# A change to a kernel

A Trainium2 kernel in raw Bass. Each change is traced through the code before it is run; then its result is given, and at the end why.

## The inputs

From the reference program:

~~~python
kernel_name = 'mk_seq_preln_d1_jaxref_r4_4c0f5b'
~~~

The reference program's inputs, by name, type and shape:

~~~text
L0_attn_x: float32 [2, 4096, 256]
L0_attn_Wq: float32 [256, 256]
L0_attn_Wk: float32 [256, 256]
L0_attn_Wv: float32 [256, 256]
L0_attn_Wo: float32 [256, 256]
L0_attn_Wf1: float32 [256, 16]
L0_attn_Wf2: float32 [16, 256]
L0_attn_Wg1: float32 [256, 16]
L0_attn_Wg2: float32 [16, 256]
L0_attn_norm_weight: float32 [256]
L0_ffn_w_q: float32 [256, 2048]
L0_ffn_bn_gamma: float32 [2048]
L0_ffn_bn_beta: float32 [2048]
L0_ffn_keys: float32 [8, 64, 2, 128]
L0_ffn_down_embed: float32 [4096, 256]
L0_ffn_up_embed: float32 [4096, 256]
~~~

## The kernel

This version passes the check below. Parts that the changes do not touch are left out, as marked.

~~~python
import concourse.bass as bass
from concourse import mybir
from contextlib import ExitStack
BATCH, SEQ, E = 2, 4096, 256
HEADS, D = 16, 16
P = 128
TOKENS = BATCH * SEQ
EG = E // P
TILE = 512
SUB = TILE // P
STEPS = SEQ // TILE
LN_EPS = 1e-5
FH, KD, TOPK, KEYS = 8, 128, 8, 64
QG = 2 * FH
QC = QG * KD
SIMS = QG * KEYS
EHI, ELO = 128, 32
CAND = 20
PAIRS = P // 2
NQ = 4
CP = PAIRS // NQ
DUP = 16
AG = P // 16
ROUTE = EHI + ELO + PAIRS + 2 + CAND
XSCALE = 1024.0
PSCALE = 16384.0
GSCALE = 2.0 ** -24
SIM_STEPS = 14
ROUNDER = 1.5 * 2.0 ** 23
SMALLEST = 2.0 ** -100
SUBTILES = TOKENS // P
f32 = mybir.dt.float32
f16 = mybir.dt.float16
bf16 = mybir.dt.bfloat16
u32 = mybir.dt.uint32
ALU = mybir.AluOpType
ACT = mybir.ActivationFunctionType
AX = mybir.AxisListType
PP_STEPS = 13
QUAD = 32
# ... lines 41 to 48 stand in the diff
NVD = 4
def inner(ap, n):
    if len(ap.shape) == 2:
        return ap.rearrange("p (a o) -> p a o", o=1).broadcast_to([ap.shape[0], ap.shape[1], n])
    return ap.rearrange("p a (b o) -> p a b o", o=1).broadcast_to([*ap.shape, n])
def pairs(eng, dst, a, b):
    eng.tensor_tensor(dst[:, :, 0:8], inner(a[:, :, 0], 8), b[:, :, 0:8], ALU.add)
    eng.tensor_tensor(dst[:, :, 8:12], inner(a[:, :, 1], 4), b[:, :, 0:4], ALU.add)
    for r in (2, 3):
        eng.tensor_tensor(dst[:, :, 8 + 2 * r:10 + 2 * r], inner(a[:, :, r], 2), b[:, :, 0:2], ALU.add)
    eng.tensor_tensor(dst[:, :, 16:20], a[:, :, 4:8], inner(b[:, :, 0], 4), ALU.add)
def attention(nc, x, wq, wk, wv, wo, wf1, wf2, wg1, wg2, norm_w, c_ident, c_sel, c_red, c_bm, down, x1_dram, x2t_dram, v_dram,
              cacc, ident, stage, down_mx):
    x_v = x.rearrange("b (ts p) e -> b p ts e", p=P)
    x1_v = x1_dram.rearrange("(b ts p) e -> b p ts e", b=BATCH, p=P)
    x2t_v = x2t_dram.rearrange("m p k t -> p m k t")
    with ExitStack() as ctx:
        def sb(name, shape, dt=f32):
            return ctx.enter_context(nc.sbuf_tensor(name, shape, dt))
        def ps(name, shape):
            return ctx.enter_context(nc.psum_tensor(name, shape, f32))
        def sem(name):
# ... lines 71 to 77 stand in the diff
        w_v = sb("w_v", [P, EG, E])
        w_o = sb("w_o", [P, EG, E])
        w_low = sb("w_low", [P, EG, 48])
        w_up = sb("w_up", [48, E])
        w_all = (w_v, w_low, w_q, w_k)
        w_parts = [sb(f"w_parts{k}", [P, 2, EG, w.shape[2]], f16) for k, w in enumerate(w_all)]
        w_mx = sb("w_mx", [P, 4])
        w_mx4 = sb("w_mx4", [4, 4])
        w_e4 = sb("w_e4", [4, 1], u32)
        w_diag = sb("w_diag", [4, 8])
        ones4 = sb("ones4", [4, P])
        w_scl = sb("w_scl", [P, 8])
        nw = sb("nw", [P, EG])
        eps = sb("eps", [P, 1])
        mhalf = sb("mhalf", [P, SUB])
        x_in = sb("x_in", [P, SUB, E])
        x_res = sb("x_res", [P, SUB, E])
        less = sb("less", [P, SUB])
        shift = sb("lshift", [P, SUB])
        var = sb("lvar", [P, SUB])
        veps = sb("veps", [P, SUB])
        rstd = sb("rstd", [P, SUB])
        nmr = sb("nmr", [P, SUB])
        xn = sb("xn", [P, SUB, E])
        xt = sb("xt", [P, 2, EG, TILE], f16)
        low = sb("low", [48, TILE])
        q_s = [sb(f"q_s{b}", [P, EG, TILE]) for b in range(BATCH)]
        k_s = [sb(f"k_s{b}", [P, EG, TILE]) for b in range(BATCH)]
        f_s = [sb(f"f_s{b}", [P, EG, TILE]) for b in range(BATCH)]
        g_s = [sb(f"g_s{b}", [P, EG, TILE]) for b in range(BATCH)]
        v_f = sb("v_f", [P, EG, TILE])
        v_r = sb("v_r", [P, EG, TILE])
        v_p = sb("v_p", [P, 3, EG, TILE], bf16)
        v_s = [sb(f"v_s{b}", [3 * QUAD, 4, EG, TILE], bf16) for b in range(BATCH)]
        kv = sb("kv", [P, 2, TILE])
        state = sb("state", [P, NS, TILE])
        prod = sb("prod", [P, NPROD, TILE])
        v_d = sb("v_d", [P, NVD, TILE])
        kv_p = sb("kv_p", [P, 2, TILE])
        carry = [sb(f"carry{b}", [P, UNITS]) for b in range(BATCH)]
# ... lines 118 to 128 left out
        vb = [ps(f"vb{i}", [P, TILE]) for i in range(2)]
        o_ps = ps("o_ps", [P, TILE])
# ... lines 131 to 159 left out
        s_prod = sem("s_prod")
        s_red = sem("s_red")
        s_og = sem("s_og")
# ... lines 163 to 187 left out
        CARRIES = UNITS // 4
        STACKED = 12 * 16
        WLOADS = 13
        def none_before(n):
            return isinstance(n, int) and n == 0
# ... lines 193 to 196 left out
        AWAYS = [u for u in range(UNITS) if away(u)]
# ... lines 198 to 206 left out
        def _(sp):
            for dst, src in ((ident[:], c_ident), (sel_f[:], c_sel), (red[:].rearrange("p a b -> p (a b)"), c_red),
                             (bm[:], c_bm)):
                sp.dma_start(dst, src).then_inc(s_wload, 16)
            for dst, src in ((w_q, wq), (w_k, wk), (w_v, wv), (w_o, wo)):
# ... lines 212 to 218 left out
            def load_in(n, it, b):
                if not none_before(n):
                    sp.wait_ge(s_xn, n)
                sp.dma_start(x_in[:], x_v[b, :, bass.ds(it * SUB, SUB), :]).then_inc(s_xin, 16)
            def load_res(n, it, b):
                if not none_before(n):
# ... lines 225 to 230 left out
            def stack(n, b):
# ... lines 232 to 234 left out
                for q in range(4):
                    for part in range(3):
                        sp.dma_start(v_s[b][part * QUAD:(part + 1) * QUAD, q],
                                     v_p[q * QUAD:(q + 1) * QUAD, part]).then_inc(s_vs, 16)
# ... lines 239 to 241 left out
            def spread_values(n, b, a):
                g, dv = AWAYS[a] // D, AWAYS[a] % D
                if a >= NVD or not none_before(n):
# ... lines 245 to 247 left out
                rows = v_dram[b, g, dv // 4 * QUAD:(dv // 4 + 1) * QUAD, :].rearrange("(h o i) t -> h o i t", o=1, i=4)
                sp.dma_start(v_d[:, a % NVD, :], rows[:, :, dv % 4, :].broadcast_to([P // D, D, TILE])).then_inc(
# ... lines 250 to 257 left out
            def during(n, it, b, tail, head, later):
                for u in range(UNITS):
# ... lines 260 to 267 left out
                    if u == 30 and tail:
                        store(n - 1, it - 1 + b, 1 - b)
                    if away(u):
# ... lines 271 to 273 left out
                        elif head:
# ... lines 275 to 282 left out
            sp.wait_ge(s_x2st, 32 * STEPS)
            sp.wait_ge(s_down, 16)
        @block.gpsimd
        def _(pool):
            nc.gpsimd.memset(w_low[:], 0.0).then_inc(s_const, 1)
            nc.gpsimd.memset(mhalf[:], -0.5)
            nc.gpsimd.memset(eps[:], LN_EPS)
            nc.gpsimd.memset(ones4[:], 1.0)
            for b in range(BATCH):
                nc.gpsimd.memset(carry[b][:], 0.0)
            nc.gpsimd.memset(cacc[:], 0.0)
            nc.gpsimd.memset(x2[:, :, E:E + 1], 1.0)
            pool.drain().then_inc(s_const, 1)
            def head_rstd(n):
                pool.wait_ge(s_var, n + 1)
                nc.gpsimd.tensor_tensor(rstd[:], veps[:], mhalf[:], ALU.pow).then_inc(s_rstd, 1)
            def tail_rstd(n):
                pool.wait_ge(s_var2, n + 1)
                nc.gpsimd.tensor_tensor(rstd2[:], veps2[:], mhalf[:], ALU.pow).then_inc(s_rstd2, 1)
            def third_part(n, g):
                pool.wait_ge(s_v2, n * EG + g + 1)
                i = nc.gpsimd.tensor_tensor(v_p[:, 2, g, :], v_r[:, g, :], v_p[:, 1, g, :], ALU.subtract)
                if g == EG - 1:
                    i.then_inc(s_vsplit, 1)
            def away_kv(n, it, b, u):
                a = aways(u)
                pool.wait_ge(s_vd[a % NVD], ((it * 2 + b) * (NW // NVD) + a // NVD + 1) * 16)
                if a >= 2 or not none_before(n):
                    m, v = (n, AWAYS[a - 2]) if a >= 2 else (n - 1, AWAYS[a - 2])
                    pool.wait_ge(s_scan, m * UNITS + v + 1)
                nc.gpsimd.tensor_tensor(kv_p[:, a % 2, :], v_d[:, a % NVD, :], k_s[b][:, u // D, :], ALU.mult).then_inc(s_kvp, 1)
            def heavy(n, it, b, tail, head):
                pool.wait_ge(s_ppfree, n * PP_STEPS + 9)
                away_kv(n, it, b, AWAYS[0])
# ... lines 317 to 323 stand in the diff
                        away_kv(n, it, b, u + 3)
                    if head and u == 0:
                        head_rstd(n + 1)
                    if head and u in (18, 19):
                        third_part(n + 1, u - 18)
                    if tail and u == 20:
                        tail_rstd(n - 1)
            head_rstd(0)
            for g in range(EG):
                third_part(0, g)
            def body(it, first, last):
                heavy(it * 2, it, 0, not first, True)
                heavy(it * 2 + 1, it, 1, True, not last)
            passes(pool, body)
            tail_rstd(2 * STEPS - 1)
        @block.scalar
        def _(act):
            def evac(n, b, step, out, func, scale=1.0):
                act.wait_ge(s_ppfull, n * PP_STEPS + step + 1)
                nc.scalar.activation(out, pp[(b * PP_STEPS + step) % 2][0:out.shape[0], :], func,
                                     scale=scale).then_inc(s_ppfree, 1)
            def head_stats(n):
                if not none_before(n):
                    act.wait_ge(s_ppfull, (n - 1) * PP_STEPS + 2)
                    act.wait_ge(s_nmr, n)
                act.wait_ge(s_xin, n * 16 + 16)
                for s in range(SUB):
                    i = nc.scalar.activation(xn[:, s, :], x_in[:, s, :], ACT.Copy, scale=-1.0 / E, accum_out=less[:, s:s + 1])
                i.then_inc(s_less, 1)
                act.wait_ge(s_less, n + 1)
                nc.scalar.activation(shift[:], less[:], ACT.Copy, scale=E ** -0.5).then_inc(s_shift, 1)
                act.wait_ge(s_shift, n + 1)
                for s in range(SUB):
                    i = nc.scalar.activation(xn[:, s, :], x_in[:, s, :], ACT.Square, bias=shift[:, s:s + 1], scale=E ** -0.5,
# ... lines 358 to 361 left out
            def tail_stats(n):
                if not none_before(n):
# ... lines 364 to 401 left out
            def values(n, b):
                if not none_before(n):
# ... lines 404 to 426 left out
            def forget(n, b, g):
                if not (none_before(n) and g == 0):
                    act.wait_ge(s_scan, n * UNITS + g * D)
                nc.scalar.activation(fb[:], f_s[b][:, g, :], ACT.Copy).then_inc(s_fb, 1)
            def tail_sq(n, g):
                act.wait_ge(s_og, n * EG + g + 1)
# ... lines 433 to 439 left out
            def tail_x2t(n):
                if not none_before(n):
# ... lines 442 to 447 left out
            def during(n, b, tail, head, ahead):
                if head:
                    head_norm(n + 1)
                if tail:
# ... lines 452 to 454 left out
                if tail:
# ... lines 456 to 464 left out
                if tail:
# ... lines 466 to 472 left out
                if tail:
# ... lines 474 to 476 left out
                if tail:
# ... lines 478 to 509 left out
        def _(dve):
# ... lines 511 to 513 left out
            for c in range(EG):
                nc.vector.tensor_scalar(w_o[:, c, :], w_o[:, c, :], nw[:, c:c + 1], None, ALU.mult)
            for k, w in enumerate(w_all):
                i = nc.vector.tensor_reduce(w_mx[:, k:k + 1], w[:].rearrange("p c n -> p (c n)"), AX.X, ALU.max,
                                            apply_absolute_value=True)
            i.then_inc(s_wm, 1)
            def weight_scales():
                dve.wait_ge(s_wm, 2)
                nc.vector.tensor_reduce(w_mx4[:, 0:1], pp[0][0:4, 0:P], AX.X, ALU.max)
                dve.drain()
                nc.vector.tensor_scalar(w_mx4[:, 1:2], w_mx4[:, 0:1], SMALLEST, None, ALU.max)
                dve.drain()
                nc.vector.tensor_scalar(w_e4[:], w_mx4[:, 1:2].bitcast(u32), 0x7F800000, None, ALU.bitwise_and)
                dve.drain()
                nc.vector.tensor_scalar(w_mx4[:, 2:3].bitcast(u32), w_e4[:], -1.0, float((2 * 127 + 13) << 23),
                                        ALU.mult, ALU.add)
                nc.vector.tensor_scalar(w_mx4[:, 3:4].bitcast(u32), w_e4[:], float(13 << 23), None, ALU.subtract)
                dve.drain()
                nc.vector.tensor_scalar(w_diag[:, 0:4], ident[0:4, 0:4], w_mx4[:, 2:3], None, ALU.mult)
                nc.vector.tensor_scalar(w_diag[:, 4:8], ident[0:4, 0:4], w_mx4[:, 3:4], 1.0 / XSCALE, ALU.mult, ALU.mult)
                dve.drain().then_inc(s_wm, 1)
                dve.wait_ge(s_wm, 4)
                nc.vector.tensor_copy(w_scl[:], pp[1][:, 0:8])
                dve.drain().then_inc(s_ws, 1)
                for k, w in enumerate(w_all):
                    dve.wait_ge(s_wh, k + 1)
                    nc.vector.scalar_tensor_tensor(w_parts[k][:, 1], w[:], w_scl[:, k:k + 1], w_parts[k][:, 0],
                                                   ALU.mult, ALU.subtract)
                dve.drain().then_inc(s_step, 1)
            def head_low(n, b, c):
                dve.wait_ge(s_ppfree, n * PP_STEPS + c + 1)
                nc.vector.scalar_tensor_tensor(xt[:, 1, c, :], pp[(b * PP_STEPS + c) % 2][:], XSCALE, xt[:, 0, c, :],
                                               ALU.mult, ALU.subtract).then_inc(s_xl, 1)
            def head_rest(n, b, g):
                dve.wait_ge(s_ppfree, n * PP_STEPS + 3 + g)
# ... lines 549 to 555 stand in the diff
            def tail_ogn(n, g):
                if g == 0:
                    dve.wait_ge(s_rms, n + 1)
                ts = slice(g * TILE, (g + 1) * TILE)
                nc.vector.tensor_tensor(og[:, ts], pm[:, g, :], og[:, ts], ALU.mult).then_inc(s_ogn, 1)
            def tail_x1(n, half):
                if half == 0:
                    dve.wait_ge(s_attn, n + 1)
                    dve.wait_ge(s_xres, n * 16 + 16)
                    if not none_before(n):
                        dve.wait_ge(s_x1st, n * 16)
                ss = slice(2 * half, 2 * half + 2)
                i = nc.vector.tensor_tensor(x1[:, ss, :].rearrange("p s e -> p (s e)"), pm[:, half, :],
                                            x_res[:, ss, :].rearrange("p s e -> p (s e)"), ALU.add)
                if half == 1:
                    i.then_inc(s_x1, 1)
            def tail_low(n, c):
                if c == 0:
                    dve.wait_ge(s_x2h, n + 1)
                i = nc.vector.scalar_tensor_tensor(x2t[:, :, EG + c, :], pm[:, c, :].rearrange("p (s t) -> p s t", t=P), XSCALE,
                                                   x2t[:, :, c, :], ALU.mult, ALU.subtract)
                if c == EG - 1:
                    i.then_inc(s_x2t, 1)
            def tail_cacc(n):
                dve.wait_ge(s_cov, n + 1)
                for c in range(EG):
                    i = nc.vector.tensor_tensor(cacc[:, c, c * P:], pm[:, c, c * P:E + 1], cacc[:, c, c * P:], ALU.add)
                i.then_inc(s_cacc, 1)
            def kv_mult(n, b, u):
                w = u - aways(u)
                dve.wait_ge(s_vb, kept(n, u) + 1)
                if w >= 2 or not none_before(n):
                    m, v = (n, [v for v in range(u) if not away(v)][-2]) if w >= 2 else (
                        n - 1, [v for v in range(UNITS) if not away(v)][w - 2])
                    dve.wait_ge(s_scan, m * UNITS + v + 1)
                nc.vector.tensor_tensor(kv[:, w % 2, :], vb[w % 2][:], k_s[b][:, u // D, :], ALU.mult).then_inc(s_kv, 1)
            def scan(n, b, u):
# ... lines 593 to 598 left out
                if u % D == 0:
                    dve.wait_ge(s_fb, n * EG + u // D + 1)
                if u >= NS or not none_before(n):
                    dve.wait_ge(s_prod, n * UNITS + u - NS + 1)
# ... lines 603 to 605 left out
            def save_carry(n, b, j):
                dve.wait_ge(s_scan, n * UNITS + 4 * j + 4)
# ... lines 608 to 610 left out
            def heavy(n, b, tail, head, cov):
                dve.wait_ge(s_ppfree, n * PP_STEPS + 11)
                kv_mult(n, b, 0)
                for u in range(UNITS):
                    if u + 1 < UNITS and not away(u + 1):
# ... lines 616 to 619 left out
                    if tail and u == 4:
# ... lines 621 to 627 left out
                    if tail and u in (9, 10):
                        tail_ogn(n - 1, u - 9)
                    if tail and u in (16, 17):
# ... lines 631 to 633 left out
                    if tail and u in (28, 29):
# ... lines 635 to 661 left out
        def _(pe):
# ... lines 663 to 665 left out
            nc.tensor.transpose(pp[0][0:4, 0:P], w_mx[:], ident[:]).then_inc(s_wm, 1)
# ... lines 667 to 669 left out
            def pp_bank(n, b, step):
                if step >= 2 or not none_before(n):
                    pe.wait_ge(s_ppfree, n * PP_STEPS + step - 1)
                return pp[(b * PP_STEPS + step) % 2]
            def head(n, b, step, halves=(0, 1)):
                bank = pp_bank(n, b, step) if 0 in halves else pp[(b * PP_STEPS + step) % 2]
                if step < 2:
                    pe.wait_ge(s_xn, n + 1)
                    for s in range(SUB):
                        i = nc.tensor.transpose(bank[:, s * P:(s + 1) * P], xn[:, s, step * P:(step + 1) * P], ident[:])
                elif step < 9:
                    if step in (4, 5) and 0 in halves:
                        pe.wait_ge(s_vr, n * EG + step - 3)
                    if step == 2 and 0 in halves:
                        pe.wait_ge(s_xl, n * EG + EG)
                        if none_before(n):
# ... lines 686 to 701 left out
                    i.then_inc(s_ppfull, 1)
            def tail_ms(n, g):
                pe.wait_ge(s_sq, n * EG + g + 1)
                if g == 0 and not none_before(n):
                    pe.wait_ge(s_cacc, n)
                i = nc.tensor.matmul(pm[:, g, :], bm[:], sq[:, g * TILE:(g + 1) * TILE], start=True, stop=True)
                if g == EG - 1:
                    i.then_inc(s_ms, 1)
            def tail_wo(n, s):
                if s == 0:
                    pe.wait_ge(s_ogn, n * EG + EG)
                pmv = pm[:].rearrange("p c (s e) -> p (c s) e", e=E)
                for g in range(EG):
                    i = nc.tensor.matmul(pmv[:, s, :], og[:, g * TILE + s * P:g * TILE + (s + 1) * P], w_o[:, g, :],
                                         start=g == 0, stop=g == EG - 1)
                if s == SUB - 1:
                    i.then_inc(s_attn, 1)
            def tail_x2t(n, c):
                if c == 0:
                    pe.wait_ge(s_x2, n + 1)
                for s in range(SUB):
                    i = nc.tensor.transpose(pm[:, c, s * P:(s + 1) * P], x2[:, s, c * P:(c + 1) * P], ident[:])
                i.then_inc(s_x2tp, 1)
            def tail_cov(n, c, half):
                if c == 0 and half == 0:
                    pe.wait_ge(s_x2t, n + 1)
                for s in (2 * half, 2 * half + 1):
                    i = nc.tensor.matmul(pm[:, c, c * P:E + 1], x2[:, s, c * P:(c + 1) * P], x2[:, s, c * P:E + 1],
                                         start=s == 0, stop=s == SUB - 1)
                if c == EG - 1 and half == 1:
                    i.then_inc(s_cov, 1)
            def spread(n, b, u):
                if u - aways(u) >= 2 or not none_before(n):
# ... lines 735 to 758 stand in the diff
                        if u in (6, 7):
                            tail_ms(n - 1, u - 6)
                        if 13 <= u < 13 + SUB:
                            tail_wo(n - 1, u - 13)
                        if u in (26, 27):
                            tail_x2t(n - 1, u - 26)
                    if head_next:
                        if u in (4, 5):
                            head(n + 1, 1 - b, u - 4)
                        if 8 <= u < 12:
                            head(n + 1, 1 - b, 2 + (u - 8) // 2, ((u - 8) % 2,))
                        if u in (13, 15):
                            head(n + 1, 1 - b, 4, ((u - 13) // 2,))
                        if 18 <= u < 25:
                            head(n + 1, 1 - b, 5 + (u - 18) // 2, ((u - 18) % 2,))
                        if u == 27:
                            head(n + 1, 1 - b, 8, (1,))
                        if u >= 28:
                            head(n + 1, 1 - b, 9 + u - 28)
            for step in range(PP_STEPS):
                head(0, 0, step)
            def body(it, first, last):
                heavy(it * 2, 0, not first, True, not first)
# ... lines 782 to 796 stand in the diff
                for half in range(2):
                    tail_cov(n, c, half)
def fold(nc, fw_q, gamma, beta, keys, up, c_route, cacc, stage, down_mx, res):
    m_w, m_c, ones_c, ident, down_t, up_s, iota, iotav, iotac, fold_f, sides, scl = res
    with ExitStack() as ctx:
        def sb(name, shape, dt=f32):
            return ctx.enter_context(nc.sbuf_tensor(name, shape, dt))
        def ps(name, shape):
            return ctx.enter_context(nc.psum_tensor(name, shape, f32))
        def sem(name):
            return ctx.enter_context(nc.semaphore(name))
        fq = sb("fq", [P, EG, QC])
        kn = sb("kn", [KEYS, FH, 2, KD])
        kt = sb("kt", [P, QG, KEYS])
        kts = sb("kts", [P, QG, KEYS])
        wt = sb("wt", [P, QG, E])
        yw = sb("yw", [P, 2, E])
        gam = sb("gam", [P, QG])
        bet = sb("bet", [P, QG])
        mcol = sb("mcol", [P, EG])
        mrow = sb("mrow", [1, E])
        cc = sb("cc", [P, EG, E + 1])
        var = sb("var", [P, QG])
        mean = sb("mean", [P, QG])
        mh = sb("mh", [P, QG])
        s_bn = sb("s_bn", [P, QG])
        cst = sb("cst", [P, QG])
        cst3 = sb("cst3", [P, QG, 3])
        mf = sb("mf", [P, EG, SIMS])
        cf = sb("cf", [3, SIMS])
        cr = sb("cr", [3, SIMS])
        cb = sb("cb", [3, SIMS], bf16)
        c1 = sb("c1", [3, SIMS], bf16)
        c2 = sb("c2", [3, SIMS], bf16)
# ... lines 831 to 837 left out
        turn = [ps(f"ft{i}", [P, 512]) for i in range(3)]
# ... lines 839 to 848 left out
        s_dl = sem("f_dl")
# ... lines 850 to 866 left out
        NDT = EG * ELO // 4
# ... lines 868 to 870 left out
        def _(sp):
            sp.dma_start(fq[:], fw_q.rearrange("(c p) n -> p c n", p=P)).then_inc(s_ld, 16)
# ... lines 873 to 876 left out
            sp.wait_ge(s_de, NDT)
            sp.dma_start(stage[:], up.rearrange("(p l) c -> p l c", l=ELO)).then_inc(s_up, 16)
        @block.gpsimd
        def _(pool):
# ... lines 881 to 885 left out
        def _(act):
            act.wait_ge(s_ds, 1)
            for j in range(NDT):
                act.wait_ge(s_de, j + 1)
                c, l4 = j % EG, j // EG
                nc.scalar.activation(down_t[:, 0, c, l4 * 4:l4 * 4 + 4, :].rearrange("p a b -> p (a b)"),
                                     turn[j % 3][:], ACT.Copy, scale=scl[:, 0:1]).then_inc(s_dh, 1)
# ... lines 893 to 914 left out
            nc.scalar.activation(m_w[:, 0], mf[:], ACT.Copy, scale=scl[:, 2:3]).then_inc(s_mh, 1)
# ... lines 916 to 918 left out
        def _(pe):
            step = [0]
            def take(i):
                i.then_inc(s_pe, 1)
                step[0] += 1
            def free():
                if 2 <= step[0] < BY_ACT + 2:
                    pe.wait_ge(s_ea, step[0] - 1)
                elif step[0] >= 2:
                    pe.wait_ge(s_ev, step[0] - 1 - BY_ACT)
                return bank[step[0] % 2]
            def largest(k):
                pe.wait_ge(s_mx, k + 1)
                nc.tensor.transpose(ps_mx[0:1, 0:P], mx[:, 2:3], ident[:]).then_inc(s_mt, 1)
                pe.wait_ge(s_sc, k + 1)
                nc.tensor.matmul(ps_mx[:, 256:258], onesr[:], mx1[:, 2:4], start=True, stop=True).then_inc(s_bc, 1)
            for j in range(NDT):
# ... lines 936 to 938 left out
                if j >= 3:
                    pe.wait_ge(s_dl, j - 2)
                for i in range(4):
                    last = nc.tensor.transpose(turn[j % 3][:, i * P:(i + 1) * P],
                                               stage[:, l4 * 4 + i, c * P:(c + 1) * P], ident[:])
                last.then_inc(s_de, 1)
            pe.wait_ge(s_ld, 16 * LOADS)
            for j in range(NKEYT):
                b = free()
                for i in range(8):
                    g = j * 8 + i
                    last = nc.tensor.transpose(b[:, i * KEYS:(i + 1) * KEYS], kn[:, g % FH, g // FH, :], ident[0:KEYS, 0:KEYS])
                take(last)
            for j in range(NWT):
                b = free()
                for i in range(4):
                    g, c = j * 2 + i // 2, i % 2
                    last = nc.tensor.transpose(b[:, i * P:(i + 1) * P], fq[:, c, g * KD:(g + 1) * KD], ident[:])
                take(last)
            b = free()
            take(nc.tensor.transpose(b[:, 0:P], cacc[:, 0, P:E], ident[:]))
            pe.wait_ge(s_v, 1)
            b = free()
            for c in range(EG):
                last = nc.tensor.transpose(b[0:1, c * P:(c + 1) * P], mcol[:, c:c + 1], ident[:])
            take(last)
            pe.wait_ge(s_ev, step[0] - BY_ACT)
            b = free()
            for c in range(EG):
                last = nc.tensor.matmul(b[:, c * E:(c + 1) * E], mrow[0:1, c * P:(c + 1) * P], mrow[0:1, :],
                                        start=True, stop=True)
            take(last)
            pe.wait_ge(s_v, 2)
            for g in range(QG):
                b = free()
                for c in range(EG):
# ... lines 975 to 983 stand in the diff
                    last = nc.tensor.matmul(turn[half][0:3, i * KEYS:(i + 1) * KEYS], cst3[:, g, :], kt[:, g, :],
                                            start=True, stop=True)
                last.then_inc(s_cm, 1)
            for j in range(4):
                c, half = j % EG, j // EG
                for i in range(8):
                    g = half * 8 + i
                    last = nc.tensor.matmul(bank[j][:, i * KEYS:(i + 1) * KEYS], wt[:, g, c * P:(c + 1) * P], kts[:, g, :],
                                            start=True, stop=True)
                last.then_inc(s_mm, 1)
# ... lines 994 to 999 stand in the diff
            def full():
                dve.wait_ge(s_pe, step[0] + 1)
                step[0] += 1
                return bank[(step[0] - 1) % 2]
            def magnitude(matrix):
                nc.vector.tensor_reduce(mx[:, 2:3], matrix, AX.X, ALU.max, apply_absolute_value=True).then_inc(s_mx, 1)
            def scale(k, turn):
                dve.wait_ge(s_mt, turn + 1)
                nc.vector.tensor_reduce(mx1[0:1, 0:1], ps_mx[0:1, 0:P], AX.X, ALU.max)
                dve.drain()
                nc.vector.tensor_scalar(mx1[0:1, 1:2], mx1[0:1, 0:1], SMALLEST, None, ALU.max)
                dve.drain()
                nc.vector.tensor_scalar(e1[0:1, 0:1], mx1[0:1, 1:2].bitcast(u32), 0x7F800000, None, ALU.bitwise_and)
                dve.drain()
                nc.vector.tensor_scalar(mx1[0:1, 2:3].bitcast(u32), e1[0:1, 0:1], -1.0, float((2 * 127 + 13) << 23),
                                        ALU.mult, ALU.add)
                nc.vector.tensor_scalar(mx1[0:1, 3:4].bitcast(u32), e1[0:1, 0:1], float(13 << 23), None, ALU.subtract)
                dve.drain().then_inc(s_sc, 1)
                dve.wait_ge(s_bc, turn + 1)
                return nc.vector.tensor_copy(scl[:, 2 * k:2 * k + 2], ps_mx[:, 256:258])
            nc.vector.memset(onesr[:], 1.0)
            magnitude(down_mx[:])
            scale(0, 0).then_inc(s_ds, 1)
            nc.vector.tensor_scalar(mcol[:], cacc[:, :, E], 1.0 / TOKENS, None, ALU.mult).then_inc(s_v, 1)
            for j in range(NDT):
                dve.wait_ge(s_dh, j + 1)
                c, l4 = j % EG, j // EG
                nc.vector.scalar_tensor_tensor(down_t[:, 1, c, l4 * 4:l4 * 4 + 4, :].rearrange("p a b -> p (a b)"),
                                               turn[j % 3][:], scl[:, 0:1],
                                               down_t[:, 0, c, l4 * 4:l4 * 4 + 4, :].rearrange("p a b -> p (a b)"),
                                               ALU.mult, ALU.subtract).then_inc(s_dl, 1)
            dve.wait_ge(s_ld, 16 * LOADS)
            nc.vector.memset(ones_c[:], 1.0)
            nc.vector.memset(m_c[:], 0.0)
# ... lines 1034 to 1076 left out
            for half in range(2):
                dve.wait_ge(s_cm, half + 1)
                nc.vector.tensor_copy(cf[:, half * 512:(half + 1) * 512], turn[half][0:3, :])
# ... lines 1080 to 1090 left out
            nc.vector.tensor_scalar(cb[:], c1[:], ident[0:3, 0:1], None, ALU.mult)
            scale(1, 2).then_inc(s_ms, 1)
            nc.vector.scalar_tensor_tensor(cb[:], c2[:], ident[0:3, 1:2], cb[:], ALU.mult, ALU.add)
            dve.drain()
            nc.vector.scalar_tensor_tensor(cb[:], c3[:], ident[0:3, 2:3], cb[:], ALU.mult, ALU.add)
            dve.wait_ge(s_mh, 1)
            nc.vector.scalar_tensor_tensor(m_w[:, 1], mf[:], scl[:, 2:3], m_w[:, 0], ALU.mult, ALU.subtract)
            dve.drain()
            nc.vector.tensor_scalar(m_c[0:3, :], cb[:], scl[0:3, 2:3], XSCALE, ALU.mult, ALU.mult)
# ... lines 1100 to 1105 left out
def experts(nc, x1_dram, x2t_dram, out, stage, res):
    m_w, m_c, ones_c, ident, down_t, up_s, iota, iotav, iotac, fold_f, sides, scl = res
    x1_v = x1_dram.rearrange("(m p) e -> p m e", p=P)
    x2t_v = x2t_dram.rearrange("m p k t -> p m k t")
    with ExitStack() as ctx:
        def sb(name, shape, dt=f32):
            return ctx.enter_context(nc.sbuf_tensor(name, shape, dt))
        def ps(name, shape):
            return ctx.enter_context(nc.psum_tensor(name, shape, f32))
        def sem(name):
            return ctx.enter_context(nc.semaphore(name))
        xs = [sb(f"exs{i}", [P, 2, EG, P], f16) for i in range(2)]
# ... lines 1118 to 1154 left out
        ps_o = ps("ps_o", [P, 512])
# ... lines 1156 to 1159 left out
        s_simh = sem("e_simh")
# ... lines 1161 to 1211 left out
        def _(sp):
            def load_xs(m, i):
                reach(sp, s_simh, 2 * m - 2)
                sp.dma_start(xs[i][:].rearrange("p a c t -> p (a c t)"),
# ... lines 1216 to 1245 left out
        def _(pool):
# ... lines 1247 to 1306 left out
        def _(act):
# ... lines 1308 to 1412 left out
        def _(pe):
            def sims(m, it, i, lo, hi):
# ... lines 1415 to 1419 left out
                for step in range(lo, hi):
# ... lines 1421 to 1425 left out
                    if k == 0:
                        last = nc.tensor.matmul(ps_s[:], ones_c[:], m_c[:, cols], start=True, stop=False)
                    else:
                        c, (xpart, wpart) = (k - 1) // 3, ((0, 0), (0, 1), (1, 0))[(k - 1) % 3]
                        last = nc.tensor.matmul(ps_s[:], xs[i][:, xpart, c, :], m_w[:, wpart, c, cols], start=False,
# ... lines 1431 to 1433 left out
            def turn(m, taken):
# ... lines 1435 to 1443 left out
                reach(pe, s_gh, m * AG + j - 1)
                for k in range(4):
                    out_k, l = ps_h[j % 2][:, k, :], 4 * j + k
                    for c in range(EG):
                        nc.tensor.matmul(out_k, down_t[:, 0, c, l, :], xt[i][:, 0, c, :], start=c == 0, stop=False)
                        nc.tensor.matmul(out_k, down_t[:, 0, c, l, :], xt[i][:, 1, c, :], start=False, stop=False)
                        last = nc.tensor.matmul(out_k, down_t[:, 1, c, l, :], xt[i][:, 0, c, :], start=False,
                                                stop=c == EG - 1)
                last.then_inc(s_h, 1)
            def weights(m, c):
                pe.wait_ge(s_oc, NQ * m + c + 1)
                reach(pe, s_g, m * AG + 2 * c - 2)
                for p in range(CP):
                    for part in range(2):
                        for b in range(2):
                            rows = slice(b * FH * TOPK, (b + 1) * FH * TOPK)
                            last = nc.tensor.matmul(ps_a[c % 2 * 2 + b][:, p, :], uh[c][rows, p, :], vl[c][rows, part, p, :],
                                                    start=part == 0, stop=part == 1)
                            if p == CP - 1 and part == 1:
                                last.then_inc(s_a[b], 1)
            def combine(m, i, j):
                if j == 0:
                    pe.wait_ge(s_gl, m * AG + AG)
                    reach(pe, s_y, m)
                for l in range(4 * j, 4 * j + 4):
                    nc.tensor.matmul(ps_o[:, 0:E], gp[i][:, 0, l, :], up_s[:, 0, l, :], start=l == 0, stop=False)
                    nc.tensor.matmul(ps_o[:, 0:E], gp[i][:, 0, l, :], up_s[:, 1, l, :], start=False, stop=False)
                    last = nc.tensor.matmul(ps_o[:, 0:E], gp[i][:, 1, l, :], up_s[:, 0, l, :], start=False, stop=l == ELO - 1)
                if j == AG - 1:
                    last.then_inc(s_o, 1)
            sims(0, 0, 0, 0, SIM_STEPS)
            sims(1, 0, 1, 0, SIM_STEPS)
            hidden(0, 0, 0, 0)
            hidden(0, 0, 0, 1)
# ... lines 1478 to 1483 stand in the diff
            for j in range(4, AG):
                hidden(0, 0, 0, j)
            pe.wait_ge(s_ul, 1)
            def period(m, it, i, first, left):
                if not early(m):
                    combine(m - 2, i, AG - 1)
                for j in range(AG):
                    if j % 2 == 0:
                        weights(m, j // 2)
                    if left > 1 and j == 3:
                        turn(m + 1, 2 * m + 9 if left > 4 else 2 * SUBTILES)
                    if left > 4:
                        sims(m + 4, *later(it, i, 4), SIM_AT[j], SIM_AT[j + 1])
                    if left > 1:
                        hidden(m + 1, *later(it, i, 1), j)
                    if j and not first:
                        combine(m - 1, 1 - i, j - 1)
            passes(pe, period)
            combine(SUBTILES - 2, 0, AG - 1)
            for j in range(AG):
                combine(SUBTILES - 1, 1, j)
        @block.vector
        def _(dve):
            def largest(m, i):
                dve.wait_ge(s_ss, 2 * m + 2)
                nc.vector.memset(held[:], 0.0)
                for g in range(QG):
                    last = nc.vector.max(s8[:, g, :], ss[i][:, g * KEYS:(g + 1) * KEYS])
                last.then_inc(s_big, 1)
            def indices(m, i, lo, hi):
                if lo == 0:
                    dve.drain()
                    reach(dve, s_ij, m)
# ... lines 1517 to 1574 left out
            def finish(m, it, i):
# ... lines 1576 to 1578 left out
                nc.vector.scalar_tensor_tensor(y[i][:], ps_o[:, 0:E], scl[:, 9:10], x1[i][:], ALU.mult, ALU.add).then_inc(s_y, 1)
# ... lines 1580 to 1653 left out
            finish(SUBTILES - 1, SUBTILES // 2 - 1, 1)
def build(nc, x, wq, wk, wv, wo, wf1, wf2, wg1, wg2, norm_w, fw_q, gamma, beta, keys, down, up,
          c_ident, c_sel, c_red, c_bm, c_route, out):
    x1_dram = nc.dram_tensor("x1_dram", (TOKENS, E), f32, kind="Internal").ap()
    v_dram = nc.dram_tensor("v_dram", (2, EG, P, TILE), f32, kind="Internal").ap()
    x2t_dram = nc.dram_tensor("x2t_dram", (SUBTILES, P, 2 * EG, P), f16, kind="Internal").ap()
    with ExitStack() as ctx:
        cacc = ctx.enter_context(nc.sbuf_tensor("cacc", [P, EG, E + 1], f32))
        ident = ctx.enter_context(nc.sbuf_tensor("ident", [P, P], f32))
        stage = ctx.enter_context(nc.sbuf_tensor("stage", [P, ELO, E], f32))
        down_mx = ctx.enter_context(nc.sbuf_tensor("down_mx", [P, 2], f32))
        attention(nc, x, wq, wk, wv, wo, wf1, wf2, wg1, wg2, norm_w, c_ident, c_sel, c_red, c_bm, down, x1_dram, x2t_dram,
                  v_dram, cacc, ident, stage, down_mx)
        def sb(name, shape, dt=f32):
            return ctx.enter_context(nc.sbuf_tensor(name, shape, dt))
        res = (
            sb("m_w", [P, 2, EG, SIMS], f16),
            sb("m_c", [P, SIMS], bf16),
            sb("ones_c", [P, P], bf16),
            ident,
            sb("down_t", [P, 2, EG, ELO, EHI], f16),
            sb("up_s", [P, 2, ELO, E], f16),
            sb("iota", [P, EHI], f16),
            sb("iotav", [P, ELO], f16),
            sb("iotac", [P, CAND], f16),
            sb("fold_f", [P, PAIRS], f16),
            sb("sides", [P, 2]),
            sb("scl", [P, 10]),
        )
        fold(nc, fw_q, gamma, beta, keys, up, c_route, cacc, stage, down_mx, res)
        experts(nc, x1_dram, x2t_dram, out.rearrange("b t e -> (b t) e"), stage, res)
INPUTS = ["L0_attn_x", "L0_attn_Wq", "L0_attn_Wk", "L0_attn_Wv", "L0_attn_Wo", "L0_attn_Wf1", "L0_attn_Wf2", "L0_attn_Wg1",
          "L0_attn_Wg2", "L0_attn_norm_weight", "L0_ffn_w_q", "L0_ffn_bn_gamma", "L0_ffn_bn_beta", "L0_ffn_keys",
          "L0_ffn_down_embed", "L0_ffn_up_embed"]
# ... lines 1688 to 1698 stand in the diff
    route[:, EHI:EHI + ELO] = np.arange(ELO)
    route[:, EHI + ELO:EHI + ELO + PAIRS] = (tok // 32 * 16 + tok % 16)[:, None] == np.arange(PAIRS)
    route[:, ROUTE - CAND - 2] = second == 0
    route[:, ROUTE - CAND - 1] = second == 1
    route[:, ROUTE - CAND:] = np.arange(CAND)
    f = np.float32
    return {
        "c_ident": np.eye(P, dtype=f),
        "c_sel": sel.reshape(3 * QUAD, -1).astype(f),
        "c_red": red.reshape(P, -1).astype(f) * f(D ** -0.5),
        "c_bm": bm.astype(f) * f(1.0 / D),
        "c_route": route.astype(f),
    }
def kernel(**inputs):
    import numpy as np
    import concourse.bacc as bacc
    from concourse.bass_utils import run_bass_kernel_spmd
    nc = bacc.Bacc("TRN2", target_bir_lowering=False, num_devices=1)
# ... lines 1717 to 1726 stand in the diff
    r = run_bass_kernel_spmd(nc, [arrays], core_ids=[0])
    return r.results[0]["out_x"]
~~~

## The check

Each version is built for the chip and then run in the instruction-level simulator with its race detector on. The run must end, and the outputs must be finite and agree with the reference within bounds. A version can fail by a data race, a semaphore race, a deadlock, NaN or inf, wrong values, a read of memory that it has not written, or a refusal by the build. The simulator fills memory that was never written with NaN and refuses most reads of bytes that still belong to an earlier tile.

## Change 1, to the kernel above

~~~diff
--- before.py
+++ after.py
@@ -41,8 +41,7 @@
 UNITS = EG * D
 NS = 8
 NPROD = 8
-FOUR = 4
-NBATCH = UNITS // FOUR
+LAG = 6
 AWAY = (2, 5, 7)
 NW = UNITS // 8 * len(AWAY)
 NK = UNITS - NW
@@ -71,7 +70,7 @@
             return ctx.enter_context(nc.semaphore(name))
         sel_f = sb("sel_f", [3 * QUAD, 4 * P])
         sel = sb("sel", [3 * QUAD, 4, P], bf16)
-        red = sb("red", [P, FOUR, QUAD])
+        red = sb("red", [P, D, P])
         bm = sb("bm", [P, P])
         og = sb("og", [P, EG * TILE])
         w_q, w_k = (og[:, k * EG * E:(k + 1) * EG * E].rearrange("p (c n) -> p c n", c=EG) for k in range(2))
@@ -317,7 +316,7 @@
                 for u in range(UNITS):
                     pool.wait_ge(s_scan, n * UNITS + u + 1)
                     if u >= NPROD or not none_before(n):
-                        pool.wait_ge(s_red, n * NBATCH + (u - NPROD) // FOUR + 1)
+                        pool.wait_ge(s_red, n * UNITS + u - NPROD + 1)
                     nc.gpsimd.tensor_tensor(prod[:, u % NPROD, :], state[:, u % NS, :], q_s[b][:, u // D, :],
                                             ALU.mult).then_inc(s_prod, 1)
                     if u + 3 < UNITS and away(u + 3):
@@ -549,7 +548,7 @@
                 nc.vector.scalar_tensor_tensor(v_r[:, g, :], pp[(b * PP_STEPS + 2 + g) % 2][:], w_scl[:, 4:5], v_p[:, 0, g, :],
                                                ALU.mult, ALU.subtract).then_inc(s_vr, 1)
             def tail_gate(n, b, g):
-                dve.wait_ge(s_red, n * NBATCH + (g + 1) * D // FOUR)
+                dve.wait_ge(s_red, n * UNITS + (g + 1) * D)
                 dve.wait_ge(s_ppfree, n * PP_STEPS + PP_STEPS)
                 nc.vector.tensor_tensor(og[:, g * TILE:(g + 1) * TILE], o_ps[:], g_s[b][:, g, :],
                                         ALU.mult).then_inc(s_og, 1)
@@ -735,24 +734,21 @@
                     pe.wait_ge(s_kv, kept(n, u) - 1)
                 nc.tensor.matmul(vb[(u - aways(u)) % 2][:], sel[:, u % 4, :], v_s[b][:, u % D // 4, u // D, :], start=True,
                                  stop=True).then_inc(s_vb, 1)
-            def reduce(n, k):
-                pe.wait_ge(s_prod, n * UNITS + FOUR * k + FOUR)
-                if k % FOUR == 0 and not (none_before(n) and k == 0):
-                    pe.wait_ge(s_og, n * EG + k // FOUR)
-                for j in range(FOUR):
-                    last = nc.tensor.matmul(o_ps[QUAD * j:QUAD * (j + 1), :], red[:, k % FOUR, :],
-                                            prod[:, (FOUR * k + j) % NPROD, :], start=k % FOUR == 0, stop=k % FOUR == FOUR - 1)
-                last.then_inc(s_red, 1)
+            def reduce(n, u):
+                pe.wait_ge(s_prod, n * UNITS + u + 1)
+                if u % D == 0 and not (none_before(n) and u == 0):
+                    pe.wait_ge(s_og, n * EG + u // D)
+                nc.tensor.matmul(o_ps[:], red[:, u % D, :], prod[:, u % NPROD, :],
+                                 start=u % D == 0, stop=u % D == D - 1).then_inc(s_red, 1)
             def heavy(n, b, tail, head_next, cov):
                 pe.wait_ge(s_vs, n * STACKED + STACKED)
                 for u in range(UNITS):
                     if not away(u):
                         spread(n, b, u)
-                    if u % FOUR == 0:
-                        if u >= NPROD:
-                            reduce(n, u // FOUR - 2)
-                        elif tail:
-                            reduce(n - 1, NBATCH - 2 + u // FOUR)
+                    if u >= LAG:
+                        reduce(n, u - LAG)
+                    elif tail:
+                        reduce(n - 1, UNITS - LAG + u)
                     if cov and u < 4:
                         tail_cov(n - 2, u // 2, u % 2)
                     if tail:
@@ -782,15 +778,20 @@
                 heavy(it * 2 + 1, 1, True, not last, not first)
             passes(pe, body)
             n = 2 * STEPS - 1
-            for k in range(NBATCH - 2, NBATCH):
-                reduce(n, k)
+            for v in range(UNITS - LAG, UNITS):
+                reduce(n, v)
             for c in range(EG):
                 for half in range(2):
                     tail_cov(n - 1, c, half)
+            def keep_busy(count):
+                for _ in range(count):
+                    nc.tensor.matmul(vb[0][:], ident[:], w_o[:].rearrange("p c n -> p (c n)"), start=True, stop=True)
             for g in range(EG):
                 tail_ms(n, g)
+            keep_busy(6)
             for s in range(SUB):
                 tail_wo(n, s)
+            keep_busy(5)
             for c in range(EG):
                 tail_x2t(n, c)
             for c in range(EG):
@@ -975,9 +976,13 @@
                     last = nc.tensor.matmul(b[:, 0:E + 1], fq[:, c, g * KD:(g + 1) * KD], cc[:, c, :],
                                             start=c == 0, stop=c == EG - 1)
                 take(last)
+            def keep_busy(count):
+                for _ in range(count):
+                    nc.tensor.matmul(turn[2][:], ident[:], fq[:, 0, 0:512], start=True, stop=True)
+            pe.wait_ge(s_dl, NDT)
+            keep_busy(7)
             pe.wait_ge(s_v, 4)
             pe.wait_ge(s_ev, step[0] - BY_ACT)
-            pe.wait_ge(s_dl, NDT)
             for half in range(2):
                 for i in range(8):
                     g = half * 8 + i
@@ -994,6 +999,7 @@
                 if j == 2:
                     largest(1)
             largest(2)
+            keep_busy(9)
         @block.vector
         def _(dve):
             step = [BY_ACT]
@@ -1478,6 +1484,8 @@
             sims(2, 1, 0, 0, SIM_STEPS)
             hidden(0, 0, 0, 2)
             hidden(0, 0, 0, 3)
+            for _ in range(16):
+                nc.tensor.matmul(ps_o[:], xs[0][:, 0, 0, :], m_w[:, 0, 0, 0:512], start=True, stop=True)
             turn(0, 6)
             pe.wait_ge(s_rtf, 1)
             sims(3, 1, 1, 0, SIM_STEPS)
@@ -1688,11 +1696,11 @@
 def constants():
     import numpy as np
     k, m = np.arange(P)[:, None, None], np.arange(P)[None, None, :]
+    dv = np.arange(D)[None, :, None]
     row, i = np.arange(3 * QUAD)[:, None, None] % QUAD, np.arange(4)[None, :, None]
     sel = (row // 4 == m // D) & (row % 4 == i)
-    m4, slot = np.arange(QUAD)[None, None, :], np.arange(FOUR)[None, :, None]
-    red = (k // D == m4 // FOUR) & (m4 % FOUR == slot)
-    bm = np.arange(P)[:, None] % QUAD // FOUR == np.arange(P)[None, :] % QUAD // FOUR
+    red = (k // D == m // D) & (m % D == dv)
+    bm = np.arange(P)[:, None] // D == np.arange(P)[None, :] // D
     tok, second = np.arange(P), np.arange(P) % 32 // 16
     route = np.zeros((P, ROUTE))
     route[:, 0:EHI] = np.arange(EHI)
@@ -1717,10 +1725,6 @@
     arrays = {f"in_{n}": np.ascontiguousarray(inputs[n]) for n in INPUTS} | constants()
     wv = arrays["in_L0_attn_Wv"].reshape(E, EG, HEADS // EG, 4, 4).transpose(0, 1, 3, 2, 4)
     arrays["in_L0_attn_Wv"] = np.ascontiguousarray(wv.reshape(E, E))
-    h, d = np.arange(P) % QUAD // FOUR, np.arange(P) % FOUR * FOUR + np.arange(P) // QUAD
-    rows = (np.arange(EG)[:, None] * P + (h * D + d)[None, :]).reshape(-1)
-    for n, axis in (("in_L0_attn_Wo", 0), ("in_L0_attn_norm_weight", 0), ("in_L0_attn_Wg2", 1)):
-        arrays[n] = np.ascontiguousarray(np.take(arrays[n], rows, axis=axis))
     args = [nc.dram_tensor(n, a.shape, mybir.dt.from_np(a.dtype), kind="ExternalInput").ap() for n, a in arrays.items()]
     args.append(nc.dram_tensor("out_x", (BATCH, SEQ, E), f32, kind="ExternalOutput").ap())
     build(nc, *args)
~~~

### Trace

1. The hunks, in order.
- Constants: `FOUR` and `NBATCH` go, `LAG = 6` comes.
- `red` grows from [128,4,32] to [128,16,128] f32.
- Pool `heavy`: the `s_red` wait is counted per unit.
- DVE `tail_gate`: the `s_red` wait is counted per unit.
- PE `reduce`: one full-width matmul into `o_ps` per unit, called `LAG` units late.
- Attention epilogue: six reduces, plus `keep_busy` matmuls into `vb[0]`.
- Fold: `keep_busy` into `turn[2]`, the `s_dl` wait moved up, and nine more matmuls at the end.
- Experts prologue: 16 matmuls into `ps_o`, reading `xs[0]` and `m_w`.
- `constants`: new `red` and `bm`.
- `kernel`: the permutation of Wo, norm weight and Wg2 is removed.

2. Values. `red = (k // D == m // D) & (m % D == dv)` sends unit dv of head h to row 16h+dv. For u=17, g=1 and dv=1, so head 3 lands on row 49 of group 1, the natural index 128+49. Wo, the norm weight and Wg2 are now natural too. `bm` groups by `// D` and is scaled by 1/16. `red` broadcasts to [128,16,128] and its DMA view has 2048 columns on both sides. `sel` and the Wv permutation do not depend on this. The values agree.

3. Space. `red` goes from 512 to 8192 bytes per partition. The printed tensors add up to about 195,300 bytes, `cacc` and `stage` included, against about 208 KiB usable. Lines 118 to 128 hold further tensors and are left out, so the total cannot be formed. This stays tight but undecided.

4. `s_red` counts. Pool at u=8, n=0 waits 1, meaning reduce(0,0) has released slot 0. At n=1, u=0 it waits 32-8+1=25, so reduce(0,24) is done, and unit 24 is the last user of slot 0. At u=7 it waits 32. The gate waits n*32+16 for g=0 and n*32+32 for g=1. With one increment per unit, all of these are exact.

5. Accumulation. `start=u % D == 0` clears the bank on all four quadrants at u=0 and u=16. Before each start, `pe.wait_ge(s_og, n * EG + u // D)` holds until DVE has read the earlier group. For n=1, u=0 that is 2, both gates of n=0. The DVE read of `o_ps` waits for the group's last matmul. No bank conflict arises here.

6. Could the lag form a cycle? PE at loop 6 issues `spread(6)`, then reduce(n,0), which needs gate(n-1,1). That gate needs reduce(n-1,31), issued at loop 5. `tail_ms(n-1,1)` at loop 7 already needed that gate, through `s_sq`. PE at loop 22 issues `spread(22)`, then reduce(n,16), which needs gate(n,0). That gate needs reduce(n,15), issued at loop 21. Next comes `spread(24)`, so gate(n,0) must be issued before kv_mult(24). The DVE call sites of the gates are left out. Prod u-6 needs scan u-6 and DVE reaches it without a later spread, so the ordinary trips make progress.

7. Attention epilogue. `range(UNITS - LAG, UNITS)` issues 26 to 31, the six that are missing. `keep_busy(6)` writes `vb[0]`. Its last DVE reader is a `kv_mult`, which is ahead of the final scan, the products and the gate. `tail_ms` waits `s_sq`, which follows `s_og`, so that read is over. `w_o` as [128,512] f32 and `ident` are already written, and one output fills one bank. Closed.

8. Fold. `keep_busy(7)` writes `turn[2]` after `pe.wait_ge(s_dl, NDT)`. Each `s_dl` increment follows the DVE read, which itself waits `s_dh` for the ACT read. The later `turn[half]` uses slots 0 and 1 only. Moving the wait up cannot block, since DVE's NDT loop stands before its `s_ld` wait. `fq` is loaded, and 0:512 is inside its 2048 columns. The last nine matmuls touch the same bank. Closed for the printed readers.

9. Experts, the output side. `ps_o[:]` is one bank of 512 f32. Its first real use is `combine`, later on the same PE queue with `start=l == 0`. The Trainium skill states that matmuls start and complete in program order. `finish` reads only after `s_o`. Closed. `m_w` is finished in fold.

10. Experts, the input side. `xs[0][:, 0, 0, :]` is the stationary operand of all 16 matmuls. `sims(2, 1, 0, ...)` used this slot for m=2 just before. Who overwrites it next? `load_xs(4, 0)` does, under `reach(sp, s_simh, 2 * m - 2)`, a wait for 6.

11. What does `s_simh >= 6` cover? `sims` for m=0, 1 and 2 yield two halves each: 2+2+2=6. The value is reached once the matmuls of sims(2) have completed on PE. At that moment PE may still be in hidden(0,2), hidden(0,3) or the 16 new matmuls. The 16 matmuls carry no increment, and nothing in the printed gate of `load_xs` refers to them. The passing code had no read of `xs[0]` between sims(2) and sims(4), so that gate was enough there.

12. Could another edge order them? The first `s_simh` increment that implies the dummies are done comes from sims(3), the 7th. The load of m=4 asks for 6. The rest of the SP stream is left out (1216 to 1245), so an earlier wait in SP order, on something PE does after the dummies, cannot be excluded. PE needs m=4 in the first period, which calls for an early load. Each dummy streams 512 columns, about 213 ns warm, so the 16 occupy over 3 µs, beside a DMA of roughly 2 µs fixed cost. An overlap is realistic.

13. Weighing. Values, counts and accumulation close. The open points are SBUF room, which is tight, and the gate positions in left-out lines. The only concrete fault is the unprotected re-read of `xs[0]` against the DMA for m=4, whose printed wait ends at sims(2). The forecast is a data race on `xs[0]`, held with moderate confidence because the SP order is not printed.

Verdict before the run: it fails with a data race (chance of passing: 45 in 100).

### Result

The version failed with a data race.

~~~text
RaceCondition: Single-core race (core 0)
READ(exs0) without proper synchronization with prior op WRITE(exs0) that updates e_xs0 to 48, but this READ only waited on e_xs0 >= 32. The prior op is SDMA packets on HWDGE queue of SP (qSPDynamicHW) engines 0,1,2,3,4,5,6,7,8,9,10,11,12,13,14,15 (#490 on engine 0).
Prior Instruction I-6353 :  SP DMACopy wait:S[e_simh]>=6 out=[dt.float16@exs0_set:[[512, 128], [1, 512]]] in=[dt.float16@x2t_dram_set+262144:[[512, 128], [1, 512]]] queue=qSPDynamicHW mode=Copy oob_is_err=True cce_op=AluOpType.bypass single_packet=False ant_dge_precooked=True  update:S[e_xs0]+=16
Current Instruction I-7771 :  PE Matmult out=[dt.float32@ps_o_set:[[512, 128], [1, 512]]] in=[dt.float16@m_w_set:[[4096, 128], [1, 512]], dt.float16@exs0_set:[[512, 128], [1, 128]]] start_tensor_calc=True stop_tensor_calc=True tile_size=(128, 128) tile_position=(0, 0) 
~~~

## Trying a fix

Steps 10 to 12 found it: the SP copy waits `e_simh` >= 6 and raises `e_xs0` to 48, the load for m=4, while the dummy matmul into `ps_o` has waited only for 32. It needs a stationary operand that is not reloaded; `m_w` is resident.

~~~diff
--- before.py
+++ after.py
@@ -1486,5 +1486,5 @@
             hidden(0, 0, 0, 3)
             for _ in range(16):
-                nc.tensor.matmul(ps_o[:], xs[0][:, 0, 0, :], m_w[:, 0, 0, 0:512], start=True, stop=True)
+                nc.tensor.matmul(ps_o[:], m_w[:, 0, 0, 0:P], m_w[:, 0, 0, 0:512], start=True, stop=True)
             turn(0, 6)
             pe.wait_ge(s_rtf, 1)
~~~

The 16 matmuls no longer read `xs[0]`, so the wait for 6 again covers every earlier reader. `m_w` is written in fold and the printed experts code only reads it. Both operands stay f16, and no count or allocation changes. `ps_o` is restarted by the first `combine`. The remaining risk is a later fault hidden by this one, in left-out lines or in the full-width reduce values; the values were traced as consistent. Chance of passing: 90 in 100.

The patched version passed the check.

The pass confirms that `xs[0]` was the only fault this check met; the patched version was not run on a chip. The patch cures the fault: the filler no longer reads a buffer that SP refills. All 16 matmuls stay in place, without an added wait; only their stationary data differ. Mending the gate in `load_xs` with a semaphore on the last filler would also serve, but would hold back the m=4 load.

## Why change 1 failed

A read must be ordered against the next writer of its buffer; the rule comes from the message and the code. Before the change `load_xs` needed only the gate on `s_simh`, because as far as the lines print PE did not read slot 0 after `sims(2)` and before `sims(4)`.

On a chip the product is discarded. `combine` restarts `ps_o[:, 0:E]` with `start=l == 0`, which the PSUM page says overwrites, and `finish` reads only `0:E`. DMA and engine ports are separate by the SBUF page. So the output should be unharmed and only the checker objects (not run).

The trace in hindsight. Steps 10 and 11 decided it and hold. Step 11's two increments per m rest on left-out lines, though the formula `2 * m - 2` agrees. Step 12's overlap estimate was a guess, and its doubt about the unseen SP stream is settled: no earlier wait orders the load.

The patched version keeps the larger `red` and the new reduce schedule, so the doubts of steps 3 and 6 about space and gate positions are settled for the check.

To carry over. When filler matmuls are added to keep PE busy, check each operand's next writer: if the buffer is refilled by a DMA gated on an earlier consumer's semaphore, a filler read after that consumer is uncovered unless another wait orders the two. Constants that are not rewritten avoid this.
